# A change to a kernel

A Trainium2 kernel in raw Bass. Each change is traced through the code before it is run; then its result is given, and at the end why.

## The inputs

The reference program's inputs, by name, type and shape:

~~~text
x: float32 [1250, 1024]
src: int32 [20000]
dst: int32 [20000]
edge_weight: float32 [20000]
L0_gnn_qmask: float32 [50, 60, 2]
L0_gnn_W1: float32 [1024, 512]
L0_gnn_b1: float32 [512]
L0_gnn_gate_w: float32 [4, 1024, 1]
L0_gnn_gate_b: float32 [4, 1]
L1_gnn_bias: float32 [1024]
L2_gnn_W: float32 [1024, 1024]
L2_gnn_b: float32 [1024]
L3_gnn_W: float32 [1024, 1024]
L3_gnn_a: float32 [1, 2048]
~~~

## The kernel

This version passes the check below. Parts that the changes do not touch are left out, as marked.

~~~python
from contextlib import ExitStack
import concourse.bass as bass
from concourse import mybir
ALU = mybir.AluOpType
ACT = mybir.ActivationFunctionType
AX_X = mybir.AxisListType.X
F32 = mybir.dt.float32
F32R = mybir.dt.float32r
BF16 = mybir.dt.bfloat16
F16 = mybir.dt.float16
I32 = mybir.dt.int32
I16 = mybir.dt.int16
P = 128
D = 1024
HID = 512
GATES = 4
N = 1250
E = 20000
T = -(-N // P)
NP = T * P
KT = D // P
WT_TILES = KT
SPAN = 5
WINDOWS = N // SPAN
PER_GROUP = 10
CELL_GROUPS = WINDOWS // PER_GROUP
WEIGHT_GROUPS = -(-D // (PER_GROUP * SPAN))
GROUP_NODES = PER_GROUP * SPAN
CELLS = T * SPAN
WCELLS = KT * SPAN
EP = 125
EDGE_TILES = 2
EDGE_ROWS = E // EP // EDGE_TILES
SPARE = WINDOWS * EP - E
RING = 3
HALF_GROUP = PER_GROUP // 2
FIRST_STEP = 2
PER_STEP = 4
LEAD = 2
CHUNKS = 5
GENERAL_CHUNKS = E // (EP * CHUNKS)
HALF = NP // 2
HT = T // 2
BANK = 512
GRP = 2
GROUPS = T // GRP
GC = GRP * P
# ... lines 48 to 54 stand in the diff
LN_STEPS = 3
NORM_STEPS = 4
EPS_LN = 1e-5
EPS_GAT = 1e-5
SLOPE = 0.1
LOGIT_FLOOR = -887.2
KIB = 1024
def build_program(nc, x, src, dst, edge_weight, w1, b1, gate_w, gate_b, bias1, w2, b2, w3, att, out):
    ctx = ExitStack()
    base = -(-nc.sbuf_base // 64) * 64
    limit = nc.sbuf_usable_end
    R_Y = base
    R_W = R_Y + 80 * KIB
    R_C = R_W + 64 * KIB
    R_X = R_C + T * NP * 2
    R_S = R_X + 32 * KIB
    places = [R_S]
    def at(name, shape, dtype, offset):
        return nc.alloc_sbuf_tensor_at(name, shape, dtype, offset=offset)
    def small(name, shape, dtype):
        size = 4 if dtype in (F32, F32R, I32) else 2
        for n in shape[1:]:
            size *= n
        offset = places[0]
        places[0] = -(-(offset + size) // 32) * 32
        assert places[0] <= limit, name
        return at(name, shape, dtype, offset)
    def sem(name):
        return ctx.enter_context(nc.semaphore(name))
    def sems(name, n):
        return [sem(f"{name}{i}") for i in range(n)]
    ps = ctx.enter_context(nc.psum_tensor("ps", [P, 8 * BANK], F32))
    x1_dram = nc.dram_tensor("x_after_0", (NP, D), F32).ap()
    x2_dram = nc.dram_tensor("x_after_1", (NP, D), F32).ap()
# ... lines 89 to 131 left out
    gat_sums = [at(f"gat_sums{j}", [P, D], F32, R_Y + (32 + 4 * j) * KIB) for j in range(GRP)]
    elu_neg = [at(f"elu_neg{j}", [P, D], F32, R_Y + (40 + 4 * j) * KIB) for j in range(GRP)]
# ... lines 134 to 196 left out
    zeros = small("zeros", [P, P], BF16)
# ... lines 198 to 223 left out
    rden = small("rden", [P, GRP, 2], F32)
# ... lines 225 to 227 left out
    firsts_done = sem("firsts_done")
# ... lines 229 to 309 left out
    tanh_idle = sem("tanh_idle")
# ... lines 311 to 353 left out
    gat_read = sem("gat_read")
    den_taken = sem("den_taken")
    elu_added = sem("elu_added")
    gat_pos_ready = sem("gat_pos_ready")
# ... lines 358 to 361 left out
    gat_added = sem("gat_added")
# ... lines 363 to 383 left out
    AGG2 = [[ps[:, (4 * c + 2 * j) * BANK:(4 * c + 2 * j + 2) * BANK] for j in range(GRP)] for c in range(2)]
    AGG = [ps[:, 4 * j * BANK:(4 * j + 2) * BANK] for j in range(GRP)]
    DEN = [ps[:, (2 + j) * BANK:(2 + j) * BANK + 2] for j in range(GRP)]
# ... lines 387 to 420 left out
    def scale_dve(dve, d, i):
# ... lines 422 to 431 left out
        first = nc.vector.tensor_tensor(scale[:, :], rough[:, :], step[:, :], ALU.mult)
        if d.n == 2:
            first.then_inc(scale_first, 1)
            settled(dve, scale_first, HT + i + 1)
            nc.vector.tensor_tensor(scale_dis[:, :], scale[:, :], dis[:, 1, bass.ds(2 * i, 2)], ALU.mult).then_inc(scale_ready, 1)
        else:
            first.then_inc(scale_ready, 1)
    def scale_pool(pool, i):
        done = NORM_STEPS * i
        pool.wait_ge(var_ready, i + 1)
        nc.gpsimd.tensor_tensor(rough[:, :], variance[:, :], minus_half[:, :], ALU.pow).then_inc(norm_chain0, 1)
        pool.wait_ge(norm_chain0, done + 1)
        nc.gpsimd.tensor_tensor(square[:, :], rough[:, :], rough[:, :], ALU.mult).then_inc(norm_chain0, 1)
        pool.wait_ge(norm_chain0, done + 2)
        nc.gpsimd.tensor_tensor(square[:, :], square[:, :], variance[:, :], ALU.mult).then_inc(norm_chain0, 1)
        pool.wait_ge(norm_chain0, done + 3)
        nc.gpsimd.tensor_scalar(step[:, :], square[:, :], -0.5, 1.5, ALU.mult, ALU.add).then_inc(norm_chain0, 1)
        pool.wait_ge(norm_chain0, done + 4)
        nc.gpsimd.tensor_tensor(scale0[:, i, :], rough[:, :], step[:, :], ALU.mult).then_inc(scale_first, 1)
        pool.wait_ge(scale_first, i + 1)
        nc.gpsimd.tensor_tensor(bias_scale[:, i, :], scale0[:, i, :], variance[:, :], ALU.mult).then_inc(scale_ready, 1)
    def root_act(act, d, i):
        act.wait_ge(var_ready, d.pairs(i) + 1)
        nc.scalar.activation(root[:, :], variance[:, :], ACT.Sqrt).then_inc(root_ready, 1)
# ... lines 456 to 476 left out
    def product_pe(pe, d, i, b, first, transpose_next):
# ... lines 478 to 481 left out
        for k in range(KT):
            if k == KT // 2 and transpose_next is not None:
                transpose_next()
            if first:
# ... lines 486 to 564 left out
    def _(sp):
# ... lines 566 to 650 left out
        sp.wait_ge(agg_read, 2 * GRP + T)
# ... lines 652 to 658 left out
        def store3(i, b):
            settled(sp, gat_added, 2 * i + b + 1)
            sp.dma_start(out[rows(2 * i + b), :], xres[b][:, :]).then_inc(gat_stored[b], 16)
            settled(sp, gat_stored[b], 16 * (i + 1))
        sp.wait_ge(al_ready, T)
        load3(0, 0)
        load3(0, 1)
        with sp.Fori(0, HT - 1) as i:
            for b in range(2):
                store3(i, b)
                load3(i + 1, b)
        store3(HT - 1, 0)
        for half in range(2):
            sp.wait_ge(gat_added, T + half)
            cols = slice(half * HID, (half + 1) * HID)
            sp.dma_start(out[(T - 1) * P:N, cols], xres[1][0:N - (T - 1) * P, cols]).then_inc(gat_stored[1], 16)
        sp.wait_ge(gat_stored[1], 16 * (HT + 1))
    @block.gpsimd
    def _(pool):
        nc.gpsimd.memset(ones[:, :], 1.0).then_inc(consts_done, 1)
        nc.gpsimd.memset(zeros[:, :], 0.0).then_inc(consts_done, 1)
        pool.wait_ge(consts_done, 1)
        nc.gpsimd.affine_select(out=ident[:, :], in_=ones[:, :], pattern=[[-1, P]], compare_op=ALU.is_equal, fill=0.0,
                                base=0, channel_multiplier=1).then_inc(consts_done, 1)
        nc.gpsimd.memset(ones_b[:, :], 1.0).then_inc(consts_done, 1)
        nc.gpsimd.memset(minus_half[:, :], -0.5).then_inc(firsts_done, 1)
        nc.gpsimd.iota(firsts_h[:, :], [[SPAN, WINDOWS]], base=0, channel_multiplier=0,
                       allow_small_or_imprecise_dtypes=True).then_inc(firsts_done, 1)
        nc.gpsimd.iota(row_no[:, :, :], [[EDGE_ROWS, EDGE_TILES], [-1, 2]], base=0, channel_multiplier=1,
                       allow_small_or_imprecise_dtypes=True).then_inc(firsts_done, 1)
        nc.gpsimd.iota(firsts[:, :], [[SPAN, WINDOWS]], base=0, channel_multiplier=0,
                       allow_small_or_imprecise_dtypes=True).then_inc(firsts_done, 1)
        nc.gpsimd.iota(iota_b[:, :], [[1, P]], base=0, channel_multiplier=0,
                       allow_small_or_imprecise_dtypes=True).then_inc(firsts_done, 1)
        nc.gpsimd.memset(countT[:, :, N:NP], 0).then_inc(firsts_done, 1)
        pool.wait_ge(consts_done, 3)
# ... lines 695 to 702 stand in the diff
        left_over = [ew_rest[0:EDGE_ROWS, n, :] for n in range(2)]
        nc.gpsimd.tensor_copy(part[0], ew_whole).then_inc(parts_chain, 1)
        pool.wait_ge(parts_chain, 1)
        nc.gpsimd.tensor_tensor(left_over[0], ew_whole, part[0], ALU.subtract).then_inc(parts_chain, 1)
        pool.wait_ge(parts_chain, 2)
        nc.gpsimd.tensor_copy(part[1], left_over[0]).then_inc(parts_chain, 1)
        pool.wait_ge(parts_chain, 3)
# ... lines 710 to 718 stand in the diff
                pool.wait_ge(weights_copied, a + 1)
                pool.dma_start(wt_dram[a * P:(a + 1) * P, :], weight_row[a % 2][:, :]).then_inc(weights_stored[a % 2], 16)
        pool.wait_ge(complete_ready, 1)
        whole = pool.value_load(complete[0:1, 0:1], min_val=0, max_val=1)
        with pool.If(whole == 0):
            for b in range(2):
                pool.wait_ge(count_stored[b], 16 * HT)
            nc.gpsimd.iota(iota_f[:, :], [[1, NP]], base=0, channel_multiplier=0,
                           allow_small_or_imprecise_dtypes=True).then_inc(gen_consts, 1)
            pool.wait_ge(gen_consts, 1)
            nc.gpsimd.tensor_copy(iota_h[:, :], iota_f[:, :]).then_inc(gen_consts, 1)
            with pool.Fori(0, T) as a:
                settled(pool, gen_copied, 2 * (a + 1) + 1)
                nc.gpsimd.tensor_copy(count_row[0][:, :], count_f[:, :]).then_inc(gen_row_ready, 1)
            pool.wait_ge(gen_stored, 32 * T + 1)
        pool.sem_inc(built, 1)
        pool.wait_ge(copy_landed, 16 * T)
        for t in range(T):
            pool.wait_ge(product_read[t % 2], t // 2 + 1)
            pool.dma_start(x1_dram[t * P:(t + 1) * P, 0:HID], g[:, t, :], accum_op=ALU.add).then_inc(first_stored, 16)
        pool.wait_ge(first_stored, 16 * T)
        for n, t in enumerate([*range(HT), *(HT + dd for dd in LAST_SUMS)]):
            pool.wait_ge(sum_read, T * (GATES - 1) + n + 1)
            pool.dma_start(x1_dram[t * P:(t + 1) * P, HID:D], g[:, t, :], accum_op=ALU.add).then_inc(half_stored[t // 2], 16)
        d = dense[1]
        def load1(i, b):
            pool.dma_start(xres[b][:, :], x1_dram[rows(2 * i + b), :]).then_inc(res_landed[b], 16)
        def store1(i, b):
            t = 2 * i + b
            settled(pool, product_read[b], d.pairs(i + 1))
            nc.gpsimd.tensor_tensor(xres[b][:, :], xres[b][:, :], row_all[:, :], ALU.add).then_inc(res_added, 1)
            settled(pool, res_added, d.residuals(t + 1))
            pool.dma_start(x2_dram[rows(t), :], xres[b][:, :]).then_inc(stored[b], 16)
            settled(pool, stored[b], 16 * d.residual_pairs(i + 1))
# ... lines 753 to 765 left out
        def store2(i, b):
            settled(pool, agg_read, 2 * GRP + 2 * i + b + 1)
# ... lines 768 to 775 left out
        for b in range(2):
            settled(pool, agg_read, 2 * GRP + 2 * (HT - 1) + b + 1)
# ... lines 778 to 781 left out
        def sum_e(grp, s, first):
            n = T * grp + s
            settled(pool, att_e_ready, n + 1)
            if not first or s > 0:
# ... lines 786 to 790 left out
            else:
                if not first:
                    settled(pool, gat_ready, GRP * grp)
# ... lines 794 to 800 left out
    def _(act):
        d = dense[0]
        def take_cells(g):
# ... lines 804 to 806 left out
            def moved(to, some, first, tiles):
                d0 = g * GROUP_NODES
                return nc.scalar.activation(
                    to[:, :, d0:d0 + GROUP_NODES].rearrange("p s (n w d) -> p n w s d", n=2, d=SPAN),
                    windows[:, :, :, first:first + tiles * SPAN].rearrange("p n w (s d) -> p n w s d", d=SPAN), ACT.Copy)
            moved(countT, windows, 0, T).then_inc(counts_copied, 1)
            if g < WEIGHT_GROUPS:
                moved(weights_sd, windows, CELLS, KT).then_inc(weights_taken, 1)
        def take_weight_rows(a):
            act.wait_ge(weights_transposed, a + 1)
            act.wait_ge(weights_stored[a % 2], 16 * (a // 2))
            nc.scalar.activation(weight_row[a % 2][:, :], ROWS, ACT.Copy).then_inc(weights_copied, 1)
        def take_count_rows(a):
            act.wait_ge(count_transposed, a + 1)
            act.wait_ge(count_stored[a % 2], 16 * (a // 2))
            nc.scalar.activation(count_row[a % 2][:, :], COUNT_ROWS, ACT.Copy,
                                 accum_out=deg[:, a:a + 1]).then_inc(count_row_ready, 1)
        def take_x1(t):
            act.wait_ge(product_ready[t % 2], t // 2 + 1)
            nc.scalar.activation(g[:, t, :], PRODUCT0[t % 2], ACT.Identity,
                                 scale=scale0[:, t // 2, t % 2:t % 2 + 1]).then_inc(product_read[t % 2], 1)
        def place_bias(t):
            if t < 2:
                act.wait_ge(banks_opened, t + 1)
            if t == 0:
                act.wait_ge(bias_landed, 16)
            elif t > 1:
                act.wait_ge(product_read[t % 2], t // 2)
            act.wait_ge(scale_ready, t // 2 + 1)
            nc.scalar.activation(PRODUCT0[t % 2], b1_all[:, :], ACT.Identity,
                                 scale=bias_scale[:, t // 2, t % 2:t % 2 + 1]).then_inc(bias_placed, 1)
        def place_act(t, place):
            for n in groups_at(t, place, 0):
                take_cells(n)
            for a in tiles_behind(t, place, 1):
                if a < WT_TILES:
                    take_weight_rows(a)
            for a in tiles_behind(t, place, 2):
                take_count_rows(a)
        h_act(act, d, 0, 0)
# ... lines 847 to 853 stand in the diff
            nc.scalar.activation(w1_hi[:, k, :], w1_raw[:, k, :], ACT.Copy).then_inc(w_hi_ready, 1)
        act.wait_ge(ends_picked, 2)
        for n in range(2):
            nc.scalar.activation(edges[0:EP, n, :], PICKED[n][0:EP, 1, :], ACT.Copy).then_inc(picked_copied, 1)
        act.wait_ge(parts_picked, 3)
        for n in range(2, 5):
            nc.scalar.activation(edges[0:EP, n, :], PICKED[n][0:EP, 1, :], ACT.Copy).then_inc(picked_copied, 1)
        def widen_rows():
            act.wait_ge(ids_chain, 3)
            nc.scalar.activation(row_ids[0:EP, :, :], low_i[0:EP, :].unsqueeze(2).to_broadcast([EP, WINDOWS, 2]), ACT.Copy).then_inc(ids_ready, 1)
        def widen_parts():
            act.wait_ge(blend_chain, 6)
            nc.scalar.activation(ew_ids[0:EP, :, :, :], edges[0:EP, 2:5, :].rearrange("p n w -> p w n").unsqueeze(3).to_broadcast([EP, WINDOWS, 3, 2]),
                                 ACT.Copy).then_inc(ids_ready, 1)
# ... lines 868 to 876 stand in the diff
            if t + 1 < T and t % 2 == 0:
                place_bias(t + 1)
            if t == 0:
                widen_rows()
                widen_parts()
            if t == FIRST_STEP:
                act.wait_ge(complete_ready, 1)
                whole = act.value_load(complete[0:1, 0:1], min_val=0, max_val=1)
            place_act(t, 2)
# ... lines 886 to 891 stand in the diff
                act.wait_ge(weights_stored[b], 16 * WT_TILES // 2)
            act.sem_inc(gen_copied, 1)
            act.sem_inc(gen_countT_ready, 1)
            with act.Fori(0, T) as a:
                act.wait_ge(gen_summed, a + 1)
                act.wait_ge(gen_stored, 32 * a + 1)
                nc.scalar.activation(count_f[:, :], COUNTS, ACT.Copy,
                                     accum_out=deg[:, bass.ds(a, 1)]).then_inc(gen_copied, 1)
                for n in range(2):
                    last = nc.scalar.activation(weight_row[0][:, n * BANK:(n + 1) * BANK], WEIGHTS[n], ACT.Copy)
                last.then_inc(gen_copied, 1)
                act.wait_ge(gen_transposed, a + 1)
                nc.scalar.activation(countT[:, :, bass.ds(a * P, P)], COUNT_T.rearrange("p (s n) -> p s n", n=P),
                                     ACT.Copy).then_inc(gen_countT_ready, 1)
            act.wait_ge(gen_countT_ready, T + 1)
            act.wait_ge(gen_stored, 32 * T + 1)
# ... lines 908 to 914 stand in the diff
        def tanh(q, r, h, s):
            k = s % SLOTS
            act.wait_ge(mask_used[k], 2 * q + s // SLOTS)
            if s == 0:
                act.wait_ge(u_spread, q + 1)
            if h == 0:
                act.wait_ge(gates_ready, T * r + s + 1)
            nc.scalar.activation(mask[k][:, :], U_ALL, ACT.Tanh, bias=v[:, s:s + 1]).then_inc(tanh_ready, 1)
        def mask_hi_of(q, s):
            k = s % SLOTS
            act.wait_ge(mask_ready, T * q + s + 1)
            nc.scalar.activation(mask_hi[k][:, :], mask[k][:, :], ACT.Copy).then_inc(mask_hi_ready, 1)
        def half_act(q, r, h, split, last=False):
            for s in range(T):
                if isinstance(q, int) and q == 0 and s == 0:
                    pass
                elif s < T - 1:
                    mask_hi_of(q, s + 1)
                elif not last:
                    mask_hi_of(q + 1, 0)
                if s < T - TANH_LEAD:
                    tanh(q, r, h, s + TANH_LEAD)
                elif not last:
                    tanh(q + 1, r + h, 1 - h, s + TANH_LEAD - T)
                if isinstance(q, int) and q == 0 and s + 2 < T:
                    g_split(s + 2)
                if last:
                    if 1 <= s <= KT // 2:
                        split_act(act, dense[1], [2 * s - 2, 2 * s - 1])
                    if s >= T - TANH_LEAD + 1:
                        h_act(act, dense[1], 0, s - (T - TANH_LEAD + 1))
                if not split:
                    continue
                if h == 1 and s >= HT:
                    t = s - HT
                    act.wait_ge(sum_read, HT * q - HT + t + 1)
                    act.wait_ge(mask_used[t % SLOTS], 2 * q + 1)
                    g_split(t)
                if h == 0 and 1 <= s < 1 + HT:
                    act.wait_ge(sum_read, HT * q - HT + s)
                    g_split(s - 1 + HT)
        tanh(0, 0, 0, 0)
        act.wait_ge(dis_ready, 1)
# ... lines 958 to 965 stand in the diff
        tanh(0, 0, 0, 2)
        take_x1(T - 1)
        mask_hi_of(0, 1)
        half_act(0, 0, 0, False)
        with act.Fori(0, GATES - 1) as r:
            half_act(2 * r + 1, r, 1, True)
            half_act(2 * r + 2, r + 1, 0, True)
        half_act(2 * GATES - 1, GATES - 1, 1, False, last=True)
        transposed_act(act, dense[1], 0, 0)
        root_act(act, dense[1], 0)
        dense_act(act, dense[1], lambda i, b: None, dense[2])
        def y_act(d, i, b):
            t = 2 * i + b
            act.wait_ge(product_ready[b], d.pairs(i + 1))
            act.wait_ge(scale_ready, d.pairs(i) + 1)
            if d.n == 2:
                nc.scalar.activation(y_all[:, bass.ds(t, 1), 0, :].rearrange("p a n -> p (a n)"), PRODUCT[d.n][b], ACT.Identity,
                                     scale=scale_dis[:, b:b + 1]).then_inc(y_hi_ready, 1)
            else:
                nc.scalar.activation(y_all[:, bass.ds(t, 1), 0, :].rearrange("p a n -> p (a n)"), PRODUCT[d.n][b], ACT.Identity,
                                     scale=scale[:, b:b + 1]).then_inc(y_hi_ready, 1)
        def counts_act(grp, s, ring=cnt2):
            act.wait_ge(cnt_used[s % SLOTS], 2 * grp + s // SLOTS)
            nc.scalar.activation(ring[s % SLOTS][:, :], countT[:, s, bass.ds(grp * GC, GC)],
                                 ACT.Copy).then_inc(cnt_ready, 1)
        def first_counts():
            act.wait_ge(h_transposed[1], dense[2].pairs(HT))
            act.wait_ge(loops_added, T)
            for s in range(SLOTS):
                counts_act(0, s)
        dense_act(act, dense[2], lambda i, b: y_act(dense[2], i, b), late=first_counts)
        for s in range(SLOTS, T):
            counts_act(0, s)
        for s in range(T):
# ... lines 1000 to 1016 left out
        ALL = slice(0, D)
        def gat_take(m, j, cols=ALL, first=True):
            act.wait_ge(gat_ready, m + 1)
            if first:
                nc.scalar.activation(rden[:, j, 0:1], DEN[j][:, 0:1], ACT.Copy).then_inc(den_taken, 1)
            nc.scalar.activation(gat_sums[j][:, cols], AGG[j][:, cols], ACT.Copy).then_inc(gat_read, 1)
        def elu_act(m, j, cols=ALL):
            act.wait_ge(gat_neg_ready, m + 1)
            nc.scalar.activation(elu_neg[j][:, cols], elu_neg[j][:, cols], ACT.Exp).then_inc(gat_exp_ready, 1)
            nc.scalar.activation(gat_sums[j][:, cols], gat_sums[j][:, cols], ACT.Relu,
                                 scale=rden[:, j, 1:2]).then_inc(gat_pos_ready, 1)
        def attention_act(grp, steps, first, last):
            for s in steps:
                if s < T - 1:
                    exps(grp, s + 1)
                elif not last:
                    exps(grp + 1, 0)
                att_hi_of(grp, s)
                if first and s == HT + 2:
                    act.wait_ge(al_spread, 2)
                    nc.scalar.activation(al_all[:, AL_FIRST * P:NP], TRANSPOSED[:, 0:NP - AL_FIRST * P],
                                         ACT.Copy).then_inc(al_all_ready, 1)
                if not first and s == 2:
                    for j in range(GRP):
                        gat_take(GRP * (grp - 1) + j, j)
                if not first and s in (5, 6):
                    elu_act(GRP * (grp - 1) + s - 5, s - 5)
        def attention_start():
            nc.scalar.activation(rden[:, 0, 1:2], zeros[:, 0:1], ACT.Exp).then_inc(tanh_idle, 1)
            act.wait_ge(al_spread, 1)
            nc.scalar.activation(al_all[:, 0:AL_FIRST * P], TRANSPOSED, ACT.Copy).then_inc(al_all_ready, 1)
            exps(0, 0)
            attention_act(0, range(EARLY), True, False)
        dense_act(act, dense[3], lambda i, b: y_act(dense[3], i, b), late=attention_start)
        attention_act(0, range(EARLY, T), True, False)
# ... lines 1052 to 1059 stand in the diff
        act.wait_ge(gat_ready, T + 1)
        nc.scalar.activation(elu_neg[1][:, end], AGG[1][:, end], ACT.Exp, scale=rden[:, 1, 1:2]).then_inc(gat_exp_ready, 1)
        nc.scalar.activation(gat_sums[1][:, end], AGG[1][:, end], ACT.Relu, scale=rden[:, 1, 1:2]).then_inc(gat_pos_ready, 1)
    @block.vector
    def _(dve):
        dve.wait_ge(consts_done, 5)
        d0 = dense[0]
        def rows_before():
            dve.wait_ge(dst_landed, 16)
            nc.vector.tensor_copy(row_last[0:EDGE_ROWS, :], dst_rows[0:EDGE_ROWS, :, EP - 1]).then_inc(dst_chain, 1)
            nc.vector.tensor_copy(dst_h[0:EDGE_ROWS, :, :], dst_rows[0:EDGE_ROWS, :, :]).then_inc(dst_chain, 1)
            dve.wait_ge(firsts_done, 6)
            dve.wait_ge(dst_chain, 1)
            for t in range(EDGE_TILES):
                nc.vector.tensor_scalar(rows_below[0:EDGE_ROWS, t, :], firsts_h[0:EDGE_ROWS, :], row_last[0:EDGE_ROWS, t:t + 1], None, ALU.is_gt
                                        ).then_inc(rows_below_ready, 1)
        def pick_rows():
            dve.wait_ge(first_rows_ready, 1)
            for t in range(EDGE_TILES):
                for v in range(2):
                    nc.vector.tensor_scalar(picks[0:EDGE_ROWS, t, v, :], FIRST_ROWS[0:EDGE_ROWS, :], row_no[0:EDGE_ROWS, t, v:v + 1], None, ALU.is_equal
                                            ).then_inc(picks_ready, 1)
        def blend_ends():
            dve.wait_ge(picked_copied, 2)
            nc.vector.tensor_tensor(here[0:EP, :], PICKED[0][0:EP, 0, :], firsts[0:EP, :], ALU.is_ge).then_inc(blend_chain, 1)
            dve.wait_ge(blend_chain, 1)
            for n in range(2):
                nc.vector.copy_predicated(edges[0:EP, n, :], here[0:EP, :], PICKED[n][0:EP, 0, :]).then_inc(blend_chain, 1)
        def name_cells():
            dve.wait_ge(blend_chain, 3)
            nc.vector.tensor_copy(src_i[0:EP, :], edges[0:EP, 1, :]).then_inc(ids_chain, 1)
            nc.vector.tensor_tensor(node[0:EP, :], edges[0:EP, 0, :], firsts[0:EP, :], ALU.subtract).then_inc(ids_chain, 1)
            dve.wait_ge(ids_chain, 2)
            nc.vector.tensor_scalar(low_i[0:EP, :], src_i[0:EP, :], P - 1, None, ALU.bitwise_and).then_inc(ids_chain, 1)
# ... lines 1094 to 1145 left out
        def gates(t, count):
            if not isinstance(count, int) or count > 0:
                dve.wait_ge(gates_ready, count)
            if isinstance(count, int) and count < T:
                dve.wait_ge(product_read[t % 2], t // 2 + 1)
            nc.vector.tensor_tensor_reduce(gate_scratch[:, :], g[:, t, :], gw[:, 0:HID], 1.0, 0.0, ALU.mult, ALU.add,
                                           u[:, t:t + 1]).then_inc(u_ready, 1)
            dve.wait_ge(u_ready, count + 1)
            nc.vector.tensor_tensor_reduce(gate_scratch[:, :], g[:, t, :], gw[:, HID:2 * HID], 1.0, gb_col[:, 0:1], ALU.mult, ALU.add,
                                           v[:, t:t + 1]).then_inc(gates_ready, 1)
# ... lines 1156 to 1158 left out
                                           ALU.mult, ALU.subtract).then_inc(g_lo_ready, 1)
        stats_dve(dve, d0, 0, 0)
        rows_before()
        stats_dve(dve, d0, 0, 1)
        variance_dve(dve, d0, 0)
        pick_rows()
        transposed_dve(dve, d0, 0, 0)
        for k in range(KT):
            dve.wait_ge(w_hi_ready, k + 1)
            nc.vector.tensor_tensor(w1_lo[:, k, :], w1_raw[:, k, :], w1_hi[:, k, :].bitcast(F32),
                                    ALU.subtract).then_inc(w_lo_ready, 1)
        for t in range(T):
            place_dve(t, 0)
            if t == T - 2:
                gates(2, 2)
            place_dve(t, 1)
            if t == T - 2:
                gates(3, 3)
            if t + 2 < T:
                stats_dve(dve, d0, (t + 2) // 2, t % 2)
                if t % 2 == 1:
                    dve.wait_ge(scale_ready, (t + 1) // 2)
                    variance_dve(dve, d0, (t + 2) // 2)
            if t == 0:
                blend_ends()
            if t + 1 < T:
                transposed_dve(dve, d0, (t + 1) // 2, (t + 1) % 2)
            if t == 0:
                name_cells()
                blend_parts()
            if t == 1:
                judge()
            if t == T - 4:
                dve.wait_ge(complete_ready, 1)
# ... lines 1193 to 1198 stand in the diff
                dve.wait_ge(gw_landed, 16)
                dve.wait_ge(consts_landed, 16)
                nc.vector.tensor_copy(gb_col[:, :], gb[:, 0:1]).then_inc(gb_chain, 1)
                dve.wait_ge(gb_chain, 1)
                gates(0, 0)
                gates(1, 1)
        with dve.If(whole == 0):
            dsel = sel
            STEPS = 8
            dve.wait_ge(gen_consts, 2)
            with dve.Fori(0, T) as a:
                with dve.Fori(0, GENERAL_CHUNKS) as c:
                    n = a * GENERAL_CHUNKS + c
                    dve.wait_ge(gen_landed, 48 * (n + 1))
                    dve.wait_ge(gen_used, n + 1)
                    nc.vector.tensor_copy(ends[0:EP, :, :], ends_raw[0:EP, :, :]).then_inc(gen_chain, 1)
                    nc.vector.tensor_copy(gen_part[0:EP, 0, :], gen_ew[0:EP, :]).then_inc(gen_chain, 1)
                    dve.wait_ge(gen_chain, STEPS * n + 2)
                    nc.vector.tensor_tensor(gen_rest[0:EP, 0, :], gen_ew[0:EP, :], gen_part[0:EP, 0, :],
                                            ALU.subtract).then_inc(gen_chain, 1)
                    dve.wait_ge(gen_chain, STEPS * n + 3)
                    nc.vector.tensor_copy(gen_part[0:EP, 1, :], gen_rest[0:EP, 0, :]).then_inc(gen_chain, 1)
                    dve.wait_ge(gen_chain, STEPS * n + 4)
                    nc.vector.tensor_tensor(gen_rest[0:EP, 1, :], gen_rest[0:EP, 0, :], gen_part[0:EP, 1, :],
                                            ALU.subtract).then_inc(gen_chain, 1)
                    dve.wait_ge(gen_chain, STEPS * n + 5)
                    nc.vector.tensor_copy(gen_part[0:EP, 2, :], gen_rest[0:EP, 1, :]).then_inc(gen_chain, 1)
                    nc.vector.tensor_tensor(
                        dsel[0:EP, 0], ends[0:EP, 1, :].unsqueeze(2).to_broadcast([EP, CHUNKS, P]),
                        iota_f[0:EP, bass.ds(a * P, P)].unsqueeze(1).to_broadcast([EP, CHUNKS, P]),
                        ALU.is_equal).then_inc(gen_chain, 1)
                    dve.wait_ge(gen_chain, STEPS * n + 7)
                    for k in range(3):
                        last = nc.vector.tensor_tensor(dsel[0:EP, 1 + k], dsel[0:EP, 0],
# ... lines 1233 to 1272 left out
        def half_dve(q, h, nxt, last=False):
# ... lines 1274 to 1276 left out
                    nc.vector.tensor_copy(gb_col[:, :], gb[:, bass.ds(nxt, 1)]).then_inc(gb_chain, 1)
            for s in range(T):
                if s < T - 2:
                    mask_of(q, h, s + 2)
                elif not last:
                    mask_of(q + 1, 1 - h, s + 2 - T)
                if not (isinstance(q, int) and q == 0):
                    mask_rest(q, s)
                elif 0 < s < T - 1:
                    mask_rest(q, s + 1)
                if last:
                    if 1 <= s <= KT // 2:
                        split_dve(dve, dense[1], [2 * s - 2, 2 * s - 1])
                    if s == T - TANH_LEAD - 1:
                        stats_dve(dve, dense[1], 0, 0)
                    if s == T - TANH_LEAD:
                        stats_dve(dve, dense[1], 0, 1)
                        variance_dve(dve, dense[1], 0)
                if s == 0 and not (isinstance(q, int) and q == 0):
                    take_sums(q - 1, 1 - h)
                if isinstance(q, int) and q == 0:
                    if s + 2 < T:
                        g_rest(s + 2, s + 2)
                    if s < T - 6:
                        gates(s + 6, s + 6)
                if nxt is None:
                    continue
                if 1 <= s < 1 + HT:
                    t = s - 1 + (HT if h == 0 else 0)
                    if s == 1:
                        dve.wait_ge(sum_read, HT * q)
                        dve.wait_ge(gb_chain, nxt + 1)
                        dve.wait_ge(u_spread, q + 1)
                    gates(t, T * nxt + t)
                    if h == 0:
# ... lines 1312 to 1318 stand in the diff
        mask_rest(0, 0)
        mask_of(0, 0, 1)
        g_rest(1, 1)
        mask_rest(0, 1)
        half_dve(0, 0, None)
        dve.wait_ge(first_stored, 16 * T)
        with dve.Fori(0, GATES - 1) as r:
            half_dve(2 * r + 1, 1, r + 1)
            half_dve(2 * r + 2, 0, r + 1)
        half_dve(2 * GATES - 1, 1, None, last=True)
        take_sums(2 * GATES - 1, 1, LAST_SUMS, slice(0, 1))
        transposed_dve(dve, dense[1], 0, 0)
        take_sums(2 * GATES - 1, 1, LAST_SUMS, slice(1, HT))
        scale_dve(dve, dense[1], 0)
        d1 = dense[1]
        def residual(i, b):
            dve.wait_ge(res_landed[b], 16 * d1.residual_pairs(i + 1))
            dve.wait_ge(product_ready[b], d1.pairs(i + 1))
            settled(dve, scale_ready, d1.pairs(i) + 1)
            nc.vector.scalar_tensor_tensor(xres[b][:, :], PRODUCT[1][b], scale[:, b:b + 1], xres[b][:, :],
                                           ALU.mult, ALU.add).then_inc(product_read[b], 1)
        dense_dve(dve, d1, residual, dense[2])
        d2 = dense[2]
        def y_rest(i, b):
            t = 2 * i + b
            dve.wait_ge(y_hi_ready, t + 1)
            nc.vector.scalar_tensor_tensor(y_all[:, bass.ds(t, 1), 1, :].rearrange("p a n -> p (a n)"), PRODUCT[2][b], scale_dis[:, b:b + 1],
                                           y_all[:, bass.ds(t, 1), 0, :].rearrange("p a n -> p (a n)").bitcast(F32),
                                           ALU.mult, ALU.subtract).then_inc(product_read[b], 1)
        def self_loops():
            for t in range(T):
                nc.vector.tensor_tensor(countT[:, t, t * P:(t + 1) * P], countT[:, t, t * P:(t + 1) * P], ident[:, :],
                                        ALU.add).then_inc(loops_added, 1)
        dve.sem_inc(agg_read, 2 * GRP)
        dense_dve(dve, d2, y_rest, late=self_loops)
        def gcn_out(grp, j):
            t = GRP * grp + j
# ... lines 1356 to 1375 left out
        for grp in range(GROUPS):
# ... lines 1377 to 1384 left out
            for j in range(GRP):
# ... lines 1386 to 1415 left out
            nc.vector.tensor_tensor(att_lo[s][:, :], att_e[s][:, :], att_hi[s][:, :].bitcast(F32), ALU.subtract).then_inc(att_lo_ready, 1)
        GAT_STEPS = 2
        ALL = slice(0, D)
        def elu_start(m, j, cols=ALL, first=True):
            if first:
                dve.wait_ge(den_taken, m + 1)
                nc.vector.tensor_scalar(rden[:, j, 0:1], rden[:, j, 0:1], EPS_GAT, None, ALU.add).then_inc(gat_chain, 1)
                dve.wait_ge(gat_chain, GAT_STEPS * m + 1)
                nc.vector.reciprocal(rden[:, j, 1:2], rden[:, j, 0:1]).then_inc(gat_chain, 1)
                dve.wait_ge(gat_chain, GAT_STEPS * m + 2)
            dve.wait_ge(gat_read, m + 1)
            nc.vector.tensor_scalar(elu_neg[j][:, cols], gat_sums[j][:, cols], rden[:, j, 1:2], 0.0, ALU.mult, ALU.min
                                    ).then_inc(gat_neg_ready, 1)
        def elu_end(m, grp, j, cols=ALL):
            dve.wait_ge(gat_landed[j], 16 * (grp + 1))
            dve.wait_ge(gat_exp_ready, m + 1)
            nc.vector.scalar_tensor_tensor(elu_neg[j][:, cols], elu_neg[j][:, cols], -1.0, xres[j][:, cols], ALU.add, ALU.add
                                           ).then_inc(elu_added, 1)
            dve.wait_ge(elu_added, m + 1)
            dve.wait_ge(gat_pos_ready, m + 1)
            nc.vector.tensor_tensor(xres[j][:, cols], elu_neg[j][:, cols], gat_sums[j][:, cols], ALU.add).then_inc(gat_added, 1)
        def attention_dve(grp, steps, first, last):
            for s in steps:
                if s < T - 2:
                    logits(grp, s + 2)
                elif not last:
                    if s == T - 2 and not first:
                        dve.wait_ge(al_all_ready, 2)
                    logits(grp + 1, s + 2 - T)
                if s < T - 1:
                    att_of(grp, s + 1)
                elif not last:
                    att_of(grp + 1, 0)
                att_rest(grp, s)
# ... lines 1450 to 1457 stand in the diff
            dve.wait_ge(al_all_ready, 1)
            logits(0, 0)
            logits(0, 1)
            att_of(0, 0)
            attention_dve(0, range(EARLY), True, False)
        dense_dve(dve, d3, scores, late=attention_start)
        dve.wait_ge(al_ready, T)
        attention_dve(0, range(EARLY, T), True, False)
        with dve.Fori(1, GROUPS - 1) as grp:
            attention_dve(grp, range(T), False, False)
        attention_dve(GROUPS - 1, range(T), False, True)
        elu_start(T - 2, 0)
        elu_end(T - 2, GROUPS - 1, 0)
        elu_start(T - 1, 1, slice(0, HID))
        elu_end(T - 1, GROUPS - 1, 1, slice(0, HID))
        end = slice(HID, D)
        nc.vector.tensor_scalar(xres[1][:, end], xres[1][:, end], 1.0, None, ALU.subtract).then_inc(elu_added, 1)
        dve.wait_ge(elu_added, T + 1)
        dve.wait_ge(gat_exp_ready, T + 1)
        nc.vector.scalar_tensor_tensor(elu_neg[1][:, end], elu_neg[1][:, end], 1.0, xres[1][:, end], ALU.min, ALU.add).then_inc(gat_chain, 1)
        dve.wait_ge(gat_chain, GAT_STEPS * T + 1)
        dve.wait_ge(gat_pos_ready, T + 1)
        nc.vector.tensor_tensor(xres[1][:, end], elu_neg[1][:, end], gat_sums[1][:, end], ALU.add).then_inc(gat_added, 1)
    @block.tensor
    def _(pe):
        pe.wait_ge(consts_done, 5)
        d0 = dense[0]
        def sum_rows_below():
            pe.wait_ge(rows_below_ready, EDGE_TILES)
            for t in range(EDGE_TILES):
                last = nc.tensor.matmul(FIRST_ROWS[0:EDGE_ROWS, :], ones_b[0:EDGE_ROWS, 0:EDGE_ROWS], rows_below[0:EDGE_ROWS, t, :],
                                        start=(t == 0), stop=(t == EDGE_TILES - 1))
            last.then_inc(first_rows_ready, 1)
        def pick(place, of):
# ... lines 1492 to 1558 left out
        def open_bank(b):
            nc.tensor.matmul(PRODUCT0[b], zeros[:, :], zeros[:, 0:1].to_broadcast([P, HID]), start=True, stop=True).then_inc(banks_opened, 1)
# ... lines 1561 to 1593 left out
        with pe.If(whole == 0):
# ... lines 1595 to 1598 left out
            with pe.Fori(0, T) as a:
                pe.wait_ge(gen_copied, 2 * a + 1)
                pe.wait_ge(gen_countT_ready, a + 1)
                for lo, hi in BLOCKS:
                    nc.tensor.matmul(COUNTS[:, lo:hi], zeros[:, :], iota_h[:, lo:hi], start=True, stop=False, skip_group_check=True)
                for half, (lo, hi) in zip(WEIGHTS, weight_blocks):
                    nc.tensor.matmul(half, zeros[:, :], iota_h[:, lo:hi], start=True, stop=False, skip_group_check=True)
# ... lines 1606 to 1616 left out
                for lo, hi in BLOCKS:
                    nc.tensor.matmul(COUNTS[:, lo:hi], zeros[:, :], iota_h[:, lo:hi], start=False, stop=True, skip_group_check=True)
                for half, (lo, hi) in zip(WEIGHTS, weight_blocks):
                    last = nc.tensor.matmul(half, zeros[:, :], iota_h[:, lo:hi], start=False, stop=True, skip_group_check=True)
# ... lines 1621 to 1663 left out
        def low_pe(grp, sums):
            with pe.If(whole == 0):
                with pe.Fori(0, T) as s:
                    pe.wait_ge(low_ready, T * grp + s + 1)
                    for j in range(GRP):
# ... lines 1669 to 1676 left out
        def gcn_pe(grp, sums, ring=cnt2):
            for s in range(T):
# ... lines 1679 to 1685 left out
                for j in range(GRP):
                    if s == 0:
                        pe.wait_ge(agg_read, GRP * grp + j + 1)
# ... lines 1689 to 1707 left out
        dense_pe(pe, dense[3], free=lambda b: pe.wait_ge(agg_read, 2 * GRP + T - GRP * (1 - b)), late=lambda: spread_al(range(AL_FIRST)))
# ... lines 1709 to 1719 left out
        def gat_pe(grp, first):
            for s in range(T):
                if first:
# ... lines 1723 to 1727 left out
                for j in range(GRP):
                    if s == 0 and not first:
                        pe.wait_ge(gat_read, GRP * grp - GRP + j + 1)
                    last = gat_step(s, j, range(2))
                    if j == GRP - 1:
# ... lines 1733 to 1738 left out
        for s in range(T):
            pe.wait_ge(att_lo_ready, T * (GROUPS - 1) + s + 1)
            if s == 0:
                pe.wait_ge(gat_read, T - GRP - 1)
            gat_step(s, 0, range(2))
            if s == 0:
                pe.wait_ge(gat_read, T - GRP)
# ... lines 1746 to 1771 left out
~~~

## The check

Each version is built for the chip and then run in the instruction-level simulator with its race detector on. The run must end, and the outputs must be finite and agree with the reference within bounds. A version can fail by a data race, a semaphore race, a deadlock, NaN or inf, wrong values, a read of memory that it has not written, or a refusal by the build. The simulator fills memory that was never written with NaN and refuses most reads of bytes that still belong to an earlier tile.

## Change 1, to the kernel above

~~~diff
--- before.py
+++ after.py
@@ -48,7 +48,7 @@
 SLOTS = 5
 TANH_LEAD = 3
 AL_FIRST = T - 2
-SCALES_AHEAD = {0: 1, 1: 2, 4: 3, 7: 4}
+SCALES_AHEAD = {0: (1,), 1: (2,), 4: (3,), 7: (4,)}
 LAST_SUMS = (2, 3, 4, 0, 1)
 EARLY = 3
 TAIL = 3
@@ -695,8 +695,6 @@
         nc.gpsimd.tensor_copy(ident_b[:, :], ident[:, :]).then_inc(consts_done, 1)
         pool.wait_ge(src_landed, 16)
         nc.gpsimd.tensor_copy(src_h[0:EDGE_ROWS, :, :], src_rows[0:EDGE_ROWS, :, :]).then_inc(src_ready, 1)
-        pool.wait_ge(firsts_done, 1)
-        scale_pool(pool, 0)
         pool.wait_ge(ew_landed, 16)
         ew_whole = ew_rows[0:EDGE_ROWS, :, :].rearrange("p t c -> p (t c)")
         part = [ew_part[0:EDGE_ROWS, n, :] for n in range(3)]
@@ -710,9 +708,11 @@
         nc.gpsimd.tensor_tensor(left_over[1], left_over[0], part[1], ALU.subtract).then_inc(parts_chain, 1)
         pool.wait_ge(parts_chain, 4)
         nc.gpsimd.tensor_copy(part[2], left_over[1]).then_inc(parts_chain, 1)
+        pool.wait_ge(firsts_done, 1)
+        scale_pool(pool, 0)
         for a in range(T):
-            if a in SCALES_AHEAD:
-                scale_pool(pool, SCALES_AHEAD[a])
+            for i in SCALES_AHEAD.get(a, ()):
+                scale_pool(pool, i)
             pool.wait_ge(count_row_ready, a + 1)
             pool.dma_start(count_dram[a * P:(a + 1) * P, :], count_row[a % 2][:, :]).then_inc(count_stored[a % 2], 16)
             if a < WT_TILES:
@@ -847,7 +847,7 @@
         transposed_act(act, d, 0, 0)
         h_act(act, d, 0, 1)
         for k in range(KT):
-            if k == 2:
+            if k == 6:
                 place_bias(0)
             if k % 2 == 0:
                 act.wait_ge(w_landed[k // 2], 16)
@@ -868,9 +868,12 @@
         for t in range(T):
             if t + 1 < T:
                 transposed_act(act, d, (t + 1) // 2, (t + 1) % 2)
-            place_act(t, 0)
+            if t < T - 1:
+                place_act(t, 0)
             if t > 0:
                 take_x1(t - 1)
+            if t == T - 1:
+                place_act(t, 0)
             place_act(t, 1)
             if t + 2 < T:
                 h_act(act, d, (t + 2) // 2, t % 2)
@@ -886,6 +889,8 @@
             if t + 1 < T and t % 2 == 1:
                 place_bias(t + 1)
             place_act(t, 3)
+            if t == T - 2:
+                nc.scalar.activation(rden[:, 0, 1:2], zeros[:, 0:1], ACT.Sqrt).then_inc(tanh_idle, 1)
         with act.If(whole == 0):
             act.wait_ge(count_row_ready, T)
             for b in range(2):
@@ -908,7 +913,6 @@
         act.sem_inc(built, 1)
         act.wait_ge(norm_chain, 2)
         nc.scalar.activation(norm_root[:, :, :], norm[:, :, :], ACT.Sqrt).then_inc(norm_root_ready, 1)
-        nc.scalar.activation(rden[:, 0, 0:1], zeros[:, 0:1], ACT.Tanh).then_inc(tanh_idle, 1)
         def g_split(t):
             nc.scalar.activation(g_hi[:, t, :], g[:, t, :], ACT.Identity,
                                  scale=dis[:, 0, t:t + 1]).then_inc(g_hi_ready, 1)
@@ -958,8 +962,8 @@
         act.wait_ge(product_read[0], 1)
         g_split(0)
         act.wait_ge(count_stored[0], 16 * HT)
+        mask_hi_of(0, 0)
         tanh(0, 0, 0, 1)
-        mask_hi_of(0, 0)
         act.wait_ge(product_read[1], 1)
         g_split(1)
         act.wait_ge(product_ready[0], HT)
@@ -1052,8 +1056,10 @@
         with act.Fori(1, GROUPS - 1) as grp:
             attention_act(grp, range(T), False, False)
         attention_act(GROUPS - 1, range(T), False, True)
+        act.wait_ge(gat_added, T - GRP - 1)
         gat_take(T - 2, 0)
         elu_act(T - 2, 0)
+        act.wait_ge(gat_added, T - GRP)
         gat_take(T - 1, 1, slice(0, HID))
         elu_act(T - 1, 1, slice(0, HID))
         end = slice(HID, D)
@@ -1193,6 +1199,7 @@
                 whole = dve.value_load(complete[0:1, 0:1], min_val=0, max_val=1)
             if t == T - 2:
                 gates(4, 4)
+                gates(5, 5)
             place_dve(t, 2)
             place_dve(t, 3)
             if t == T - 3:
@@ -1312,7 +1319,6 @@
                         g_rest(t, T * nxt + t)
                 if h == 1 and s >= HT:
                     g_rest(s - HT, T * nxt + s - HT)
-        gates(5, 5)
         dve.wait_ge(counts_copied, CELL_GROUPS)
         mask_of(0, 0, 0)
         g_rest(0, 0)
@@ -1450,8 +1456,11 @@
                 if not first and s == 4:
                     for j in range(GRP):
                         elu_start(GRP * (grp - 1) + j, j)
-                if not first and s in (7, 8):
+                if not first and not last and s in (7, 8):
                     elu_end(GRP * (grp - 1) + s - 7, grp - 1, s - 7)
+            if last:
+                for j in range(GRP):
+                    elu_end(GRP * (grp - 1) + j, grp - 1, j)
         def attention_start():
             dve.wait_ge(al_ready, AL_FIRST)
             dve.wait_ge(count_landed, 16 * HT)
~~~

### Trace

1. The hunks in order.
 - `SCALES_AHEAD` values become tuples.
 - Pool: `scale_pool(pool, 0)` and its `firsts_done` wait move behind the edge-weight parts, and the loop iterates over the tuples.
 - ACT: `place_bias(0)` moves from k == 2 to k == 6.
 - ACT: at t = 9, `take_x1(8)` precedes `place_act(9, 0)`.
 - ACT: a dummy Sqrt into `rden[:, 0, 1:2]` is added at t = 8, and the dummy Tanh into `rden[:, 0, 0:1]` is removed.
 - ACT: `mask_hi_of(0, 0)` precedes `tanh(0, 0, 0, 1)`.
 - ACT: two waits on `gat_added` are added (T-GRP-1 = 7, T-GRP = 8).
 - DVE: `gates(5, 5)` moves into t = 8.
 - DVE: in the last group, `elu_end` moves from s = 7, 8 to behind the steps.

2. Constants: N = 1250 gives T = 10, HT = 5, GRP = 2, GROUPS = 5, KT = 8. `SCALES_AHEAD.get(a, ())` gives (1,) at a = 0, (2,) at 1, (3,) at 4 and (4,) at 7. Each of scales 1 to 4 runs once, at the old place. The old membership test has no remaining use in the printed lines.

3. Pool move. `scale_pool(0)` waits `var_ready >= 1`, and then `norm_chain0` 1 to 4 and `scale_first` 1. It is still the first call, so `done = 0` fits. `minus_half` is covered by `firsts_done >= 1`, still just before it. Could the parts need something that scale 0 releases? They wait `ew_landed` and `parts_chain` 1 to 4, all Pool or DMA. The issue point of the `ew` load is in left-out lines; no printed line ties that load to a scale. The part copies touch `ew_part`, `ew_rest` and `ew_rows`; the scale touches variance, `minus_half`, rough, square, step, `scale0` and `bias_scale`. No printed wait of the parts needs scale 0.

4. `place_bias(0)` at k = 6. It waits `banks_opened >= 1`, `bias_landed >= 16` and `scale_ready >= 1`. Is there a cycle ACT to Pool to DVE to ACT? `var_ready` 1 comes from `variance_dve(dve, d0, 0)`, which DVE issues before the loop `dve.wait_ge(w_hi_ready, k + 1)`. ACT has already done the first h and transposed steps, and gives `w_hi_ready` 1 to 6 before the bias. PE can at worst wait longer for `bias_placed`, and ACT's copies k = 2..5 wait only `w_landed[1]` and `w_landed[2]`, which are loads. The bias still lands once and `bias_placed` still counts 1 first. No cycle.

5. ACT at t = 9. `take_x1(8)` waits `product_ready[0] >= 5`, the fifth even product (0, 2, 4, 6, 8). Can PE's product 8 need ACT's `place_act(9, 0)`? ACT has completed all of iteration 8, including all four `place_act(8, ·)` calls and `place_bias(9)` (t = 8 is even). PE's step order is left out. Iteration 8 of ACT already waited `transposed_act` of tile 9, so PE has issued the transposes of tile 9 there. What remains of product 8 reads operands of tile 8. `take_x1(8)` writes only `g[:, 8, :]` and increments `product_read[0]` to 5, in the same order among takes. Whether `g` shares bytes with a placement buffer lies in left-out allocation lines. Nothing printed shows harm.

6. Dummy Sqrt. It reads `zeros[:, 0:1]`, BF16, set by Pool. Is that write ordered before ACT? PE waits `consts_done >= 5` before `open_bank`, and ACT waits `banks_opened` in `place_bias`; the order is transitive. The operand shapes are [P, 1] to [P, 1] F32 in SBUF, legal for ScalarE, and Sqrt(0) = 0. `rden` comes from `small`, with bytes of its own. Next writers of `rden[:, 0, 1:2]`: the Exp in `attention_start` on ACT itself, behind ACT's wait `dis_ready >= 1`, which follows `norm_root_ready` from an ACT instruction later than the Sqrt, and then DVE's `reciprocal`, behind `den_taken` from a later ACT instruction. `rden[:, 0, 0:1]` is first read by DVE after `den_taken >= m + 1`, and the Copy in `gat_take` writes it, so losing the Tanh leaves no unwritten read. `tanh_idle` receives one increment from this place before and after; no printed line waits on it.

7. The removed Tanh. Does a real Tanh depend on it? The ScalarE page says a load is placed before every activation that needs one, so the table is right for `tanh(0, 0, 0, 0)`; only the moment of loading moves.

8. `mask_hi_of(0, 0)` waits `mask_ready >= 1`. DVE issues `mask_of(0, 0, 0)`, `g_rest(0, 0)`, `mask_rest(0, 0)`, `mask_of(0, 0, 1)`. The first needs tanh 1, already issued by ACT. `g_rest(0, 0)` needs `g_split(0)`, also issued before. `mask_rest(0, 0)` needs `mask_hi` 1, and only then is tanh 2 needed. Does anything before `mask_ready` 1 need tanh 2? The body of `mask_of` is left out, but DVE's wait `counts_copied >= 25` is met by ACT's earlier copies, and its slot is mask[0] with index 0. The `count_stored[0]` wait still precedes both instructions. The order matches DVE's consumption, so this creates no cycle.

9. `gates(5, 5)` at t = 8. It waits `gates_ready >= 5`, given by gates 0 to 4 in order, and `product_read[1] >= 3`, given by `take_x1(5)`, which ACT issues in iteration 6. ACT does not wait for DVE's iteration 8 before that. Then `u_ready >= 6` is met by its own first reduction. It writes `u[:, 5]` and `v[:, 5]`. `half_dve(0, 0)` continues at `gates(6, 6)` for s = 0, so indices 0 to 9 each occur once. `gb_col` and `gw` were awaited at t = 7. `gate_scratch` is rewritten by the same engine after the previous completion was awaited. For whole == 0 the If now follows it; gates 0 to 4 already stood ahead of it.

10. Last group on DVE. Trips: group 0 has `first=True`, so no elu; groups 1, 2 and 3 of the Fori run `elu_end` at s = 7, 8 for m = 0..5. In group 4, `elu_start(6, 0)` and `elu_start(7, 1)` run at s = 4, and `elu_end(6, 3, 0)`, `elu_end(7, 3, 1)` after s = 9. The new `if last:` stands outside the s loop, so each runs once. `gat_added` goes 7, 8, and `elu_added` waits 7, 8 agree.

11. Who overwrites their inputs? `elu_end` reads `elu_neg[j]`, `gat_sums[j]` and `xres[j]`. Formerly an att handshake at s = 9 could stand behind s = 7, 8; now ACT could reach `gat_take(8, 0)` while DVE still reads `gat_sums[0]`. The added `act.wait_ge(gat_added, 7)` holds it until `elu_end(6)` has completed, and `act.wait_ge(gat_added, 8)` holds `gat_take(9, 1)` until `elu_end(7)` has. The end half, `elu_neg[1][:, end]` and `gat_sums[1][:, end]`, is also behind 8. `elu_neg[0]` is next written by `elu_start(8, 0)` on DVE, after `den_taken >= 9` and `gat_read >= 9`, which ACT issues after seeing 7. `rden[:, 0, 0:1]` was last read by `elu_start(6, 0)`, earlier still.

12. Do the new waits close a cycle? `elu_end(6)` needs `gat_landed[0] >= 64` (the load of group 3, issued by SP after `gat_added` 5 at i = 2), `gat_exp_ready >= 7` and `gat_pos_ready >= 7`, from ACT's s = 5 of group 4. `elu_end(7)` needs the same with 8, and SP's load behind `gat_added` 6. DVE's att steps of group 4 need exps, issued by ACT in its steps, and PE's ring release. PE's waits `gat_read` 7 and 8 are met at ACT's s = 2. All precede ACT's new wait. SP then sees 7, stores tile 6 and loads tile 8; `elu_end(8, 4, 0)` waits 80. The direct subtract on `xres[1][:, end]` follows the landed wait of `elu_end(9, 4, 1)`. The chain runs to the end.

13. Weighing. No fault is found in the printed lines. The riskiest new access is `gat_take(T - 2, 0)` writing `gat_sums[0]` beside the postponed `elu_end(6, 3, 0)`; `act.wait_ge(gat_added, T - GRP - 1)` closes it. Residual doubt rests on left-out lines: the aliasing of `g[:, 8, :]`, and where the `ew` load is issued. The forecast is a pass.

Verdict before the run: it passes the check (chance of passing: 86 in 100).

### Result

The version passed the check. It also gave the right result on a Trainium2 chip.

## Why change 1 passed

A near version failed with a data race:

~~~text
RaceCondition: Single-core race (core 0)
WRITE(gat_sums0_134) without proper synchronization with prior op READ(gat_sums0_134) which is DVE instruction #1206, but this WRITE is only synchronized with DVE instructions through #1204.
Prior Instruction I-4391 : DVE TensorTensor wait:S[gat_pos_ready]>=7 out=[dt.float32@xres0_51_set:[[1024, 128], [1, 1024]]] in=[dt.float32@elu_neg0_136_set:[[1024, 128], [1, 1024]], dt.float32@gat_sums0_134_set:[[1024, 128], [1, 1024]]] op=AluOpType.add  update:S[gat_added]++1
[cut]
~~~

From that version to this one:

~~~diff
--- before.py
+++ after.py
@@ -1057,6 +1057,8 @@
             attention_act(grp, range(T), False, False)
         attention_act(GROUPS - 1, range(T), False, True)
+        act.wait_ge(gat_added, T - GRP - 1)
         gat_take(T - 2, 0)
         elu_act(T - 2, 0)
+        act.wait_ge(gat_added, T - GRP)
         gat_take(T - 1, 1, slice(0, HID))
         elu_act(T - 1, 1, slice(0, HID))
~~~

The tightest place is the end of the last attention group. For that group the change moves `elu_end` from s = 7, 8 to after the whole step loop. `elu_end(6, 3, 0)` and `elu_end(7, 3, 1)` therefore read `gat_sums[0]` and `gat_sums[1]` after DVE's last `att_rest`.

ACT's `gat_take(T - 2, 0)` overwrites `gat_sums[0]` behind `gat_ready`. That follows PE's work, and PE waits on `att_lo_ready` from `att_rest`. Before the change, the `att_rest` of s = 9 stood behind both `elu_end` calls on DVE, so the chain DVE, PE, ACT covered their reads. After the move the chain still ends at that `att_rest`, which now stands before both `elu_end` calls, so it no longer covers their reads. The added `act.wait_ge(gat_added, T - GRP - 1)`, value 7, and `act.wait_ge(gat_added, T - GRP)`, value 8, order the two overwrites directly.

The near version lacks exactly these two lines. Its message names the read: the DVE add waiting `gat_pos_ready>=7`, which is `elu_end` with m = 6, instruction #1206. The write is synchronized only through #1204, likely the last `att_rest`, since `elu_end` issues two instructions. The write is likely `gat_take(T - 2, 0)`. The deciding rule, that a write must be ordered behind an earlier read on another engine, comes from the message; the skill's overview also calls unsynced access a real hazard. The run stopped at `gat_sums0`; the `gat_sums[1]` pair is not run.

The trace in hindsight. The forecast was right. Step 11 decided it: it named the overwrite of `gat_sums[0]` by `gat_take(8, 0)`, the lost cover from the step at s = 9, and the waits for 7 and 8. Step 12 showed that those waits close no cycle, with `gat_landed[0] >= 64` and `gat_added` 5 and 6 recounting correctly. Steps 3, 5 and 8 rested partly on left-out lines: the issue point of the `ew` load, the bytes of `g[:, 8, :]` and the body of `mask_of`. The pass settles those doubts for the tested run.

To carry over. When a consumer's last reads are moved behind the instruction whose signal used to release the buffer's next writer, check that the writer is still ordered behind the moved reads, for example by a wait on a semaphore that they increment, as here, and that such a wait closes no cycle.
